# A change to a kernel

A Trainium2 kernel in Tile for eight cores. Each change is traced through the code before it is run; then its result is given, and at the end why.

## The inputs

From the reference program:

~~~python
kernel_name = 'mk_adj_preln_d1_adj_r2_b501fa'
_drawn_inputs = setup_float32
def setup_float32(seed: int=0):
    np.random.seed(seed)
    _w = jnp.asarray
    def _rec_inputs():
        import jax
        import jax.numpy as jnp
        _gk = jax.random.key(0)
        x = 7.22e-05 + 1 * jax.random.normal(jax.random.fold_in(_gk, 1), (4096, 512), jnp.float32)
        _w = (1.0 + jnp.arange(4096, dtype=jnp.float32)) ** (-0.5)
        _w = _w / _w.mean()
        _pij = jnp.clip(0.000488281 * _w[:, None] * _w[None, :], 0.0, 1.0)
        _a = jax.random.uniform(jax.random.fold_in(_gk, 2), (4096, 4096)) < _pij
        _af = _a.astype(jnp.float32)
        adj = _af
        return (x, adj)
    x, adj = _rec_inputs()
    def _L0_gnn_setup():
        import jax, jax.numpy as jnp
        import numpy as np
        N = 4096
        D = 512
        key = jax.random.key(0)
        ks = jax.random.split(key, 13)
        w_scale = 1.0 / np.sqrt(D)
        inp = {'query': jax.random.normal(ks[0], (N, D), dtype=jnp.float32), 'key': jax.random.normal(ks[1], (N, D), dtype=jnp.float32), 'value': jax.random.normal(ks[2], (N, D), dtype=jnp.float32), 'adj_matrix': jax.random.randint(ks[3], (N, N), 0, 2).astype(jnp.float32), 'Wq': jax.random.normal(ks[4], (D, D), dtype=jnp.float32) * w_scale, 'bq': jax.random.normal(ks[5], (D,), dtype=jnp.float32) * 0.01, 'Wk': jax.random.normal(ks[6], (D, D), dtype=jnp.float32) * w_scale, 'bk': jax.random.normal(ks[7], (D,), dtype=jnp.float32) * 0.01, 'Wv': jax.random.normal(ks[8], (D, D), dtype=jnp.float32) * w_scale, 'bv': jax.random.normal(ks[9], (D,), dtype=jnp.float32) * 0.01, 'Wm': jax.random.normal(ks[10], (D, D), dtype=jnp.float32) * w_scale, 'bm': jax.random.normal(ks[11], (D,), dtype=jnp.float32) * 0.01}
        return inp
    _L0_gnn_all = _L0_gnn_setup()
    _L0_gnn_in = {k: v for k, v in _L0_gnn_all.items() if k in ('key', 'value', 'Wq', 'bq', 'Wk', 'bk', 'Wv', 'bv', 'Wm', 'bm')}
    del _L0_gnn_all
    return {'x': x, 'adj': adj, 'L0_gnn_key': _L0_gnn_in['key'], 'L0_gnn_value': _L0_gnn_in['value'], 'L0_gnn_Wq': _L0_gnn_in['Wq'], 'L0_gnn_bq': _L0_gnn_in['bq'], 'L0_gnn_Wk': _L0_gnn_in['Wk'], 'L0_gnn_bk': _L0_gnn_in['bk'], 'L0_gnn_Wv': _L0_gnn_in['Wv'], 'L0_gnn_bv': _L0_gnn_in['bv'], 'L0_gnn_Wm': _L0_gnn_in['Wm'], 'L0_gnn_bm': _L0_gnn_in['bm']}
def setup_float32(seed=0):
    import zlib
    import numpy as np
    out = dict(_drawn_inputs(seed))
    spreads = {}
    factors = {'L0_gnn_bq': 62.074, 'L0_gnn_bk': 64.0, 'L0_gnn_bv': 7.201, 'L0_gnn_bm': 6.729}
    for name, (base, spread) in spreads.items():
        noise = np.random.default_rng([zlib.crc32(name.encode()), seed]).standard_normal(out[name].shape)
        drawn = base * np.exp(spread * noise) if base else spread * noise
        out[name] = jnp.asarray(drawn.astype(out[name].dtype))
    for name, factor in factors.items():
        out[name] = (out[name] * factor).astype(out[name].dtype)
    return out
def setup_inputs():
    return {k: jnp.asarray(v).astype(jnp.bfloat16) for k, v in setup_float32(0).items()}
~~~

## The kernel

This version passes the check below.

~~~python
from contextlib import ExitStack
import numpy as np
from concourse import mybir, bass
from concourse.masks import make_identity
BF = mybir.dt.bfloat16
F32 = mybir.dt.float32
I32 = mybir.dt.int32
ALU = mybir.AluOpType
ACT = mybir.ActivationFunctionType
AX = mybir.AxisListType
ENG = mybir.EngineType
N = 4096
D = 512
NT = 4
SC = 2e5 / 64.0
BIT30 = 0x40000000
BIGBITS = int(np.float32(2e14).view(np.int32))
GROUPS = [list(range(8))]
def input_shard_spec():
    ax = ("core_a", "core_b", "hbm")
    row = (ax, None)
    return {"x": row, "adj": row, "L0_gnn_key": row, "L0_gnn_value": row, "L0_gnn_Wm": row, "L0_gnn_bm": (ax,)}
def kernel(tc, ins, outs):
    nc = tc.nc
    x, adj, key, value = ins["x"], ins["adj"], ins["L0_gnn_key"], ins["L0_gnn_value"]
    Wq, Wk, Wv, Wm = (ins["L0_gnn_W" + c] for c in "qkvm")
    bq, bk, bv, bm = (ins["L0_gnn_b" + c] for c in "qkvm")
    out = outs[0]
    out_v = out[:, :].rearrange("(r t p) o -> t p r o", r=8, t=NT, p=128)
    with ExitStack() as es:
        pool = lambda name, bufs: es.enter_context(tc.sbuf_pool(name=name, bufs=bufs))
        ppool = lambda name, bufs: es.enter_context(tc.psum_pool(name=name, bufs=bufs))
        cst = pool("cst", 1)
        wp = pool("wp", 1)
        adjp = pool("adjp", 3)
        ttp = pool("ttp", 6)
        mkp = pool("mkp", 2)
        pp = pool("pp", 4)
        ptp = pool("ptp", 4)
        sm = pool("sm", 4)
        yp = pool("yp", 2)
        rcv = pool("rcv", 2)
        ps_s = ppool("ps_s", 2)
        ps_t = ppool("ps_t", 2)
        ps_y = ppool("ps_y", 2)
        def ctile(shape, dt, name):
            return cst.tile(shape, dt, name=name)
        wq = wp.tile([128, 4, D], BF, name="wq", tag="w0")
        wk = wp.tile([128, 4, D], BF, name="wk", tag="w1")
        wm = ctile([64, D], BF, "wm")
        xt = ctile([128, NT, D], BF, "xt")
        kin = wp.tile([128, 4, D], BF, name="kin", tag="w2")
        bqs = ctile([128, 4], BF, "bqs")
        bks = ctile([128, 4], BF, "bks")
        bvs = ctile([128, 4], BF, "bvs")
        bms = ctile([1, 64], BF, "bms")
        ident = ctile([128, 128], BF, "ident")
        ones = ctile([1, 128], BF, "ones")
        mhalf = ctile([128, NT], F32, "mhalf")
        adjt = {}
        for t in range(NT):
            adjt[t] = None
        def load_adj(t, eng):
            adjt[t] = adjp.tile([128, N], BF, name="adjt", tag="adjt")
            eng.dma_start(out=adjt[t][:], in_=adj[t * 128:(t + 1) * 128, :])
        kp = [ctile([128, 8, D], BF, "kp%d" % u) for u in range(4)]
        vp = [ctile([128, 8, D], BF, "vp%d" % u) for u in range(4)]
        bal = ctile([128, 8, 320], BF, "bal")
        kpay = [ctile([128, D], BF, "kpay%d" % u) for u in range(4)]
        vpay = [ctile([128, D], BF, "vpay%d" % u) for u in range(4)]
        bpay = ctile([128, 320], BF, "bpay")
        w4 = lambda w: w[:, :].rearrange("(p ob) i -> p ob i", ob=4)
        b4 = lambda b: b[:].rearrange("(p ob) -> p ob", ob=4)
        r4 = lambda a: a[:, :].rearrange("(t p) d -> p t d", p=128)
        with tc.manual_schedule(engines={ENG.PE, ENG.SP, ENG.Pool, ENG.Activation, ENG.DVE}):
            nc.sync.dma_start(out=wq[:, 0:2, :], in_=w4(Wq)[:, 0:2, :])
            nc.scalar.dma_start(out=wk[:, 0:2, :], in_=w4(Wk)[:, 0:2, :])
            nc.sync.dma_start(out=kin[:], in_=r4(key))
            nc.scalar.dma_start(out=xt[:, 0:2, :], in_=r4(x)[:, 0:2, :])
            nc.sync.dma_start(out=wq[:, 2:4, :], in_=w4(Wq)[:, 2:4, :])
            nc.scalar.dma_start(out=wk[:, 2:4, :], in_=w4(Wk)[:, 2:4, :])
            nc.sync.dma_start(out=xt[:, 2:4, :], in_=r4(x)[:, 2:4, :])
            nc.scalar.dma_start(out=bqs[:], in_=b4(bq))
            warm = ctile([128, D], BF, "warm")
            nc.vector.memset(warm[:], 0.0)
            make_identity(nc, ident[:])
            nc.vector.memset(ones[:], 1.0)
            nc.vector.memset(mhalf[:], -0.5)
            nc.vector.memset(bpay[:, 256:320], 0.0)
            psw_ = ps_s.tile([128, D], F32, name="pswarm", tag="pss")
            for i in range(9):
                nc.tensor.matmul(psw_[:], lhsT=warm[:, 0:128], rhs=warm[:], start=True, stop=True)
            st = ctile([128, NT, 6], F32, "st")
            mv = ctile([128, NT, 2], F32, "mv")
            ve = ctile([128, NT], F32, "ve")
            rstd = ctile([128, NT], F32, "rstd")
            nmr = ctile([128, NT], F32, "nmr")
            h = ctile([128, NT, D], BF, "h")
            hT = ctile([128, 4, NT * 128], BF, "hT")
            def ln_stats(t0):
                for t in (t0, t0 + 1):
                    nc.vector.bn_stats(out=st[:, t, :], in_=xt[:, t, :])
                for t in (t0, t0 + 1):
                    nc.vector.bn_aggr(out=mv[:, t, :], in_=st[:, t, :])
                sl = slice(t0, t0 + 2)
                nc.vector.tensor_scalar(out=ve[:, sl], in0=mv[:, sl, 1], scalar1=1e-5, scalar2=None, op0=ALU.add)
                nc.gpsimd.tensor_tensor(out=rstd[:, sl], in0=ve[:, sl], in1=mhalf[:, sl], op=ALU.pow)
            def ln_h(t0):
                sl = slice(t0, t0 + 2)
                nc.vector.scalar_tensor_tensor(out=nmr[:, sl], in0=mv[:, sl, 0], scalar=-1.0, in1=rstd[:, sl], op0=ALU.mult, op1=ALU.mult)
                for t in (t0, t0 + 1):
                    nc.scalar.activation(out=h[:, t, :], in_=xt[:, t, :], func=ACT.Relu, bias=nmr[:, t:t + 1], scale=rstd[:, t:t + 1])
            A = ctile([128, 4, D], BF, "A")
            qT = ctile([128, 4, NT * 128], BF, "qT")
            qb = ctile([128, 4], F32, "qb")
            qbs = ctile([128, 4], F32, "qbs")
            cc_ = ctile([128, 4], BF, "cc_")
            s_sb = ctile([128, NT], F32, "s_sb")
            c_sb = ctile([128, 1], F32, "c_sb")
            wmT = ctile([128, 4, 64], BF, "wmT")
            vcopy = nc.vector.tensor_copy
            acopy = nc.scalar.copy
            psA = {}
            def a_half(o):
                for ib in range(4):
                    if o == 0:
                        pl, tg = (ps_t, "pst") if ib < 2 else (ps_y, "psy")
                        psA[ib] = pl.tile([128, D], F32, name="psA", tag=tg)
                    for ob in (o, o + 1):
                        nc.tensor.matmul(psA[ib][:], lhsT=wq[:, ob, ib * 128:(ib + 1) * 128], rhs=wk[:, ob, :], start=ob == 0, stop=ob == 3)
                    if o == 2:
                        (vcopy if ib % 2 else acopy)(out=A[:, ib, :], in_=psA[ib][:])
            def key_T(u, evac):
                ps = ps_s.tile([128, 4, 128], BF, name="psk", tag="pss")
                for jb in range(4):
                    nc.tensor.transpose(ps[:, jb, :], kin[:, u, jb * 128:(jb + 1) * 128], ident[:])
                evac(out=kpay[u][:].rearrange("p (a b) -> p a b", a=4), in_=ps[:])
            def h_T(t, evac):
                ps = ps_s.tile([128, 4, 128], BF, name="psh", tag="pss")
                for ib in range(4):
                    nc.tensor.transpose(ps[:, ib, :], h[:, t, ib * 128:(ib + 1) * 128], ident[:])
                evac(out=hT[:, :, t * 128:(t + 1) * 128], in_=ps[:])
            def small_cols():
                pc = ps_y.tile([128, 9], F32, name="pc", tag="psy")
                for g, (w, b) in enumerate(((wk, bqs), (wq, bks))):
                    for ib in range(4):
                        for ob in range(4):
                            nc.tensor.matmul(pc[:, g * 4 + ib:g * 4 + ib + 1], lhsT=w[:, ob, ib * 128:(ib + 1) * 128], rhs=b[:, ob:ob + 1], start=ob == 0, stop=ob == 3)
                for ob in range(4):
                    nc.tensor.matmul(pc[:, 8:9], lhsT=bqs[:, ob:ob + 1].to_broadcast([128, 128]), rhs=bks[:, ob:ob + 1], start=ob == 0, stop=ob == 3)
                nc.vector.tensor_copy(out=qb[:], in_=pc[:, 0:4])
                nc.vector.tensor_scalar(out=qbs[:], in0=qb[:], scalar1=SC, scalar2=None, op0=ALU.mult)
                nc.vector.tensor_copy(out=cc_[:], in_=pc[:, 4:8])
                nc.vector.tensor_copy(out=c_sb[:], in_=pc[:, 8:9])
            def q_T():
                for jb in range(4):
                    ps = ps_t.tile([128, D], F32, name="psq", tag="pst")
                    for ib in range(4):
                        nc.tensor.matmul(ps[:], lhsT=A[:, ib, jb * 128:(jb + 1) * 128], rhs=hT[:, ib, :], start=ib == 0, stop=ib == 3)
                    if jb % 2:
                        nc.vector.tensor_scalar(out=qT[:, jb, :], in0=ps[:], scalar1=qb[:, jb:jb + 1], scalar2=SC, op0=ALU.add, op1=ALU.mult)
                    else:
                        nc.scalar.activation(out=qT[:, jb, :], in_=ps[:], func=ACT.Identity, bias=qbs[:, jb:jb + 1], scale=SC)
            def s_cols():
                psn = ps_y.tile([128, NT], F32, name="psn", tag="psy")
                for t in range(NT):
                    for ib in range(4):
                        nc.tensor.matmul(psn[:, t:t + 1], lhsT=hT[:, ib, t * 128:(t + 1) * 128], rhs=cc_[:, ib:ib + 1], start=ib == 0, stop=ib == 3)
                nc.vector.tensor_scalar(out=s_sb[:], in0=psn[:], scalar1=c_sb[:], scalar2=SC, op0=ALU.add, op1=ALU.mult)
            def b_slice():
                ps = ps_t.tile([128, 4, 64], BF, name="psw", tag="pst")
                for eb in range(4):
                    nc.tensor.transpose(ps[:, eb, :], wm[:].rearrange("p (e f) -> p f e", f=4)[:, eb, :], ident[0:64, 0:64])
                acopy(out=wmT[:], in_=ps[:])
                psb = ps_t.tile([128, 4, 64], F32, name="psB", tag="pst")
                for db in range(4):
                    for eb in range(4):
                        nc.tensor.matmul(psb[:, db, :], lhsT=wv[:, eb, db * 128:(db + 1) * 128], rhs=wmT[:, eb, :], start=eb == 0, stop=eb == 3)
                pcr = ps_y.tile([1, 64], F32, name="pcr", tag="psy")
                for eb in range(4):
                    nc.tensor.matmul(pcr[:], lhsT=bvs[:, eb:eb + 1], rhs=wmT[:, eb, :], start=eb == 0, stop=eb == 3)
                acopy(out=bpay[:, 0:256].rearrange("p (a b) -> p a b", a=4), in_=psb[:])
                nc.vector.tensor_tensor(out=bpay[0:1, 256:320], in0=pcr[:], in1=bms[:], op=ALU.add)
            def val_T(mb):
                ps = ps_t.tile([128, 4, 128], BF, name="psv", tag="pst")
                for db in range(4):
                    nc.tensor.transpose(ps[:, db, :], vin[:, mb, db * 128:(db + 1) * 128], ident[:])
                acopy(out=valT[:, :, mb * 128:(mb + 1) * 128], in_=ps[:])
            def v_block(mb):
                ps = ps_t.tile([128, 8, 64], F32, name="psV", tag="pst")
                for db in range(4):
                    nc.tensor.matmul(ps[:], lhsT=valT[:, db, mb * 128:(mb + 1) * 128], rhs=bal[:, :, db * 64:(db + 1) * 64], start=db == 0, stop=False)
                nc.tensor.matmul(ps[:], lhsT=ones[:], rhs=bal[0:1, :, 256:320], start=False, stop=True)
                acopy(out=vpay[mb][:].rearrange("p (a b) -> p a b", a=8), in_=ps[:])
            tts, mxs, nms, prs, rss, ypss, pts = {}, {}, {}, {}, {}, {}, {}
            def S(t, u):
                ps = ps_s.tile([128, 1024], F32, name="pss", tag="pss")
                for hf in range(2):
                    for jb in range(4):
                        nc.tensor.matmul(ps[:, hf * 512:(hf + 1) * 512], lhsT=qT[:, jb, t * 128:(t + 1) * 128], rhs=kp[u][:, hf * 4:hf * 4 + 4, jb * 128:(jb + 1) * 128], start=jb == 0, stop=jb == 3)
                tt = ttp.tile([128, 1024], F32, name="tt", tag="tt")
                tts[t, u] = tt
                if u == 0:
                    mxs[t] = sm.tile([128, 4], F32, name="mx", tag="mx")
                av = adjt[t][:].rearrange("p (r u c) -> p r u c", r=8, u=4)[:, :, u, :]
                nc.vector.scalar_tensor_tensor(out=tt[:].rearrange("p (r c) -> p r c", r=8), in0=ps[:].rearrange("p (r c) -> p r c", r=8), scalar=s_sb[:, t:t + 1], in1=av, op0=ALU.add, op1=ALU.mult)
                mk = mkp.tile([128, 1024], F32, name="mk", tag="mk")
                nc.vector.tensor_scalar(out=mk[:].bitcast(I32), in0=tt[:].bitcast(I32), scalar1=BIT30, scalar2=BIGBITS, op0=ALU.bitwise_and, op1=ALU.bitwise_xor)
                nc.vector.tensor_tensor_reduce(out=tt[:], in0=tt[:], in1=mk[:], scale=0.5e-5, scalar=-3.0e38, op0=ALU.subtract, op1=ALU.max, accum_out=mxs[t][:, u:u + 1])
                if u == 3:
                    nms[t] = sm.tile([128, 1], F32, name="nm", tag="nm")
                    nc.vector.tensor_reduce(out=nms[t][:], in_=mxs[t][:], axis=AX.X, op=ALU.max, negate=True)
                    rss[t] = sm.tile([128, 4], F32, name="rs", tag="rs")
            def E(t, w):
                p = pp.tile([128, 1024], BF, name="p", tag="p")
                prs[t, w] = p
                nc.scalar.activation(out=p[:], in_=tts[t, w][:], func=ACT.Exp, bias=nms[t][:], scale=1.0, accum_out=rss[t][:, w:w + 1])
            def T(t, u, evac=None):
                ps = ps_t.tile([128, 8, 128], BF, name="psp", tag="pst")
                for b in range(8):
                    nc.tensor.transpose(ps[:, b, :], prs[t, u][:, b * 128:(b + 1) * 128], ident[:])
                pt = ptp.tile([128, 8, 128], BF, name="pt", tag="pt")
                pts[t, u] = pt
                (evac or acopy)(out=pt[:], in_=ps[:])
            def PV(t, u, c0=0, c1=D):
                if u == 0:
                    ypss[t, c0] = ps_y.tile([128, c1 - c0], F32, name="yps", tag="psy")
                for b in range(8):
                    nc.tensor.matmul(ypss[t, c0][:], lhsT=pts[t, u][:, b, :], rhs=vp[u][:, b, c0:c1], start=u == 0 and b == 0, stop=u == 3 and b == 7)
            def recip(t):
                ssum = sm.tile([128, 1], F32, name="ssum", tag="ssum")
                nc.vector.reduce_sum(out=ssum[:], in_=rss[t][:], axis=AX.X)
                r = sm.tile([128, 1], F32, name="r", tag="r")
                nc.vector.reciprocal(out=r[:], in_=ssum[:])
                return r
            def F(t):
                r = recip(t)
                mine = yp.tile([128, D], BF, name="mine", tag="mine")
                nc.vector.scalar_tensor_tensor(out=mine[:], in0=ypss[t, 0][:], scalar=r[:], in1=xt[:, t, :], op0=ALU.mult, op1=ALU.add)
                every = rcv.tile([128, 8, D], BF, name="every", tag="every")
                with tc.collective(replica_groups=GROUPS, shared_outs=[every[:]], sems=1) as cc:
                    (recv,) = cc.sems
                    cc.remote_dma_broadcast_einops(every[:], mine[:], remote_sem=recv, repeat="R p f -> S p R f")
                    cc.wait_inc(recv, 16, acquire=[every[:]])
                nc.sync.dma_start(out=out_v[t], in_=every[:])
            with tc.collective(replica_groups=GROUPS, shared_outs=[k[:] for k in kp + vp] + [bal[:]], sems=9) as cc:
                def send(dst, src, i):
                    cc.remote_dma_broadcast_einops(dst[:], src[:], remote_sem=cc.sems[i], repeat="R p f -> S p R f")
                    cc.wait_inc(cc.sems[i], 16, acquire=[dst[:]])
                a_half(0)
                ln_stats(0)
                key_T(0, acopy)
                key_T(1, acopy)
                key_T(2, acopy)
                key_T(3, acopy)
                ln_h(0)
                wv = wp.tile([128, 4, D], BF, name="wv", tag="w2")
                nc.sync.dma_start(out=wv[:], in_=w4(Wv))
                nc.sync.dma_start(out=wm[:], in_=Wm[:, :])
                nc.scalar.dma_start(out=bks[:], in_=b4(bk))
                nc.scalar.dma_start(out=bvs[:], in_=b4(bv))
                nc.scalar.dma_start(out=bms[:], in_=bm[:].rearrange("(a o) -> a o", a=1))
                send(kp[0], kpay[0], 0)
                send(kp[1], kpay[1], 1)
                h_T(0, acopy)
                h_T(1, acopy)
                ln_stats(2)
                a_half(2)
                load_adj(0, nc.sync)
                small_cols()
                vin = wp.tile([128, 4, D], BF, name="vin", tag="w1")
                valT = wp.tile([128, 4, D], BF, name="valT", tag="w0")
                nc.sync.dma_start(out=vin[:], in_=r4(value))
                ln_h(2)
                h_T(2, vcopy)
                h_T(3, acopy)
                q_T()
                s_cols()
                b_slice()
                send(bal, bpay, 4)
                send(kp[2], kpay[2], 2)
                send(kp[3], kpay[3], 3)
                S(0, 0)
                load_adj(1, nc.sync)
                S(0, 1)
                for u in range(4):
                    val_T(u)
                for u in range(4):
                    v_block(u)
                    send(vp[u], vpay[u], 5 + u)
                S(0, 2)
                S(0, 3)
            load_adj(2, nc.sync)
            S(1, 0)
            E(0, 0)
            E(0, 1)
            S(1, 1)
            T(0, 0)
            E(0, 2)
            load_adj(3, nc.sync)
            S(1, 2)
            T(0, 1)
            E(0, 3)
            PV(0, 0)
            S(1, 3)
            T(0, 2)
            PV(0, 1)
            S(2, 0)
            T(0, 3)
            E(1, 0)
            PV(0, 2)
            S(2, 1)
            E(1, 1)
            PV(0, 3)
            F(0)
            T(1, 0)
            E(1, 2)
            S(2, 2)
            T(1, 1)
            E(1, 3)
            PV(1, 0)
            S(2, 3)
            T(1, 2)
            PV(1, 1)
            S(3, 0)
            T(1, 3)
            E(2, 0)
            PV(1, 2)
            S(3, 1)
            E(2, 1)
            PV(1, 3)
            F(1)
            T(2, 0)
            E(2, 2)
            S(3, 2)
            T(2, 1)
            E(2, 3)
            PV(2, 0)
            S(3, 3)
            T(2, 2)
            PV(2, 1)
            T(2, 3)
            E(3, 0)
            PV(2, 2)
            PV(2, 3)
            E(3, 1)
            E(3, 2)
            E(3, 3)
            F(2)
            every = rcv.tile([128, 2, 8, 256], BF, name="every", tag="every")
            with tc.collective(replica_groups=GROUPS, shared_outs=[every[:]], sems=2) as cc:
                T(3, 0, vcopy)
                T(3, 1, vcopy)
                PV(3, 0, 0, 256)
                T(3, 2, vcopy)
                PV(3, 1, 0, 256)
                T(3, 3, vcopy)
                PV(3, 2, 0, 256)
                PV(3, 3, 0, 256)
                r = recip(3)
                mine = yp.tile([128, 2, 256], BF, name="mine", tag="mine")
                for c in range(2):
                    c0, c1 = c * 256, c * 256 + 256
                    if c:
                        for u in range(4):
                            PV(3, u, c0, c1)
                    nc.vector.scalar_tensor_tensor(out=mine[:, c, :], in0=ypss[3, c0][:], scalar=r[:], in1=xt[:, 3, c0:c1], op0=ALU.mult, op1=ALU.add)
                    cc.remote_dma_broadcast_einops(every[:, c], mine[:, c, :], remote_sem=cc.sems[c], repeat="R p f -> S p R f")
                    cc.wait_inc(cc.sems[c], 16, acquire=[every[:, c]])
                    nc.sync.dma_start(out=out_v[3][:, :, c0:c1], in_=every[:, c])
~~~

## The check

Each version is built for the chip and then run in the instruction-level simulator with its race detector on. The run must end, and the outputs must be finite and agree with the reference within bounds. A version can fail by a data race, a semaphore race, a deadlock, NaN or inf, wrong values, a read of memory that it has not written, or a refusal by the build. The simulator fills memory that was never written with NaN and refuses most reads of bytes that still belong to an earlier tile. Tile gives a tile its slot at its first write; tiles of one tag take their slots in the order in which the code first writes them, while other ready work may be reordered; a deadlock over slots is found when the kernel is built. The race detector takes semaphore waits and drains, with what follows from them, as order. Queue order serves between TensorE's matmuls and transposes, except in the row-tile case below; on another engine it does not order a compute instruction's write after an earlier compute instruction's read, whatever the distance. It also counts as data races, when nothing orders them, two engines on one PSUM bank and 32-partition quadrant, reads included; two matmuls from different row tiles of one tiling mode into one bank and quadrant; and two Pool instructions in which different Q7 cores both read or both write the same 16 partitions, the cores being counted from each operand's start partition. A wait on an engine's compute instruction covers its earlier compute instructions. Most reads of SBUF or PSUM bytes last written under another tensor's name are refused, padding included.

## Change 1, to the kernel above

~~~diff
--- before.py
+++ after.py
@@ -73,22 +73,28 @@
         b4 = lambda b: b[:].rearrange("(p ob) -> p ob", ob=4)
         r4 = lambda a: a[:, :].rearrange("(t p) d -> p t d", p=128)
         with tc.manual_schedule(engines={ENG.PE, ENG.SP, ENG.Pool, ENG.Activation, ENG.DVE}):
+            wv = wp.tile([128, 4, D], BF, name="wv", tag="w3")
             nc.sync.dma_start(out=wq[:, 0:2, :], in_=w4(Wq)[:, 0:2, :])
             nc.scalar.dma_start(out=wk[:, 0:2, :], in_=w4(Wk)[:, 0:2, :])
-            nc.sync.dma_start(out=kin[:], in_=r4(key))
-            nc.scalar.dma_start(out=xt[:, 0:2, :], in_=r4(x)[:, 0:2, :])
+            nc.sync.dma_start(out=xt[:, 0:2, :], in_=r4(x)[:, 0:2, :])
+            nc.scalar.dma_start(out=kin[:], in_=r4(key))
             nc.sync.dma_start(out=wq[:, 2:4, :], in_=w4(Wq)[:, 2:4, :])
             nc.scalar.dma_start(out=wk[:, 2:4, :], in_=w4(Wk)[:, 2:4, :])
             nc.sync.dma_start(out=xt[:, 2:4, :], in_=r4(x)[:, 2:4, :])
-            nc.scalar.dma_start(out=bqs[:], in_=b4(bq))
+            nc.sync.dma_start(out=wv[:], in_=w4(Wv))
+            nc.sync.dma_start(out=wm[:], in_=Wm[:, :])
             warm = ctile([128, D], BF, "warm")
             nc.vector.memset(warm[:], 0.0)
             make_identity(nc, ident[:])
+            nc.gpsimd.dma_start(out=bqs[:], in_=b4(bq))
+            nc.gpsimd.dma_start(out=bks[:], in_=b4(bk))
+            nc.gpsimd.dma_start(out=bvs[:], in_=b4(bv))
+            nc.gpsimd.dma_start(out=bms[:], in_=bm[:].rearrange("(a o) -> a o", a=1))
             nc.vector.memset(ones[:], 1.0)
             nc.vector.memset(mhalf[:], -0.5)
             nc.vector.memset(bpay[:, 256:320], 0.0)
             psw_ = ps_s.tile([128, D], F32, name="pswarm", tag="pss")
-            for i in range(9):
+            for i in range(7):
                 nc.tensor.matmul(psw_[:], lhsT=warm[:, 0:128], rhs=warm[:], start=True, stop=True)
             st = ctile([128, NT, 6], F32, "st")
             mv = ctile([128, NT, 2], F32, "mv")
@@ -252,45 +258,40 @@
                 key_T(0, acopy)
                 key_T(1, acopy)
                 key_T(2, acopy)
+                ln_h(0)
                 key_T(3, acopy)
-                ln_h(0)
-                wv = wp.tile([128, 4, D], BF, name="wv", tag="w2")
-                nc.sync.dma_start(out=wv[:], in_=w4(Wv))
-                nc.sync.dma_start(out=wm[:], in_=Wm[:, :])
-                nc.scalar.dma_start(out=bks[:], in_=b4(bk))
-                nc.scalar.dma_start(out=bvs[:], in_=b4(bv))
-                nc.scalar.dma_start(out=bms[:], in_=bm[:].rearrange("(a o) -> a o", a=1))
                 send(kp[0], kpay[0], 0)
-                send(kp[1], kpay[1], 1)
-                h_T(0, acopy)
-                h_T(1, acopy)
+                a_half(2)
                 ln_stats(2)
-                a_half(2)
-                load_adj(0, nc.sync)
+                h_T(0, vcopy)
+                h_T(1, vcopy)
+                ln_h(2)
                 small_cols()
                 vin = wp.tile([128, 4, D], BF, name="vin", tag="w1")
                 valT = wp.tile([128, 4, D], BF, name="valT", tag="w0")
                 nc.sync.dma_start(out=vin[:], in_=r4(value))
-                ln_h(2)
+                load_adj(0, nc.sync)
+                b_slice()
                 h_T(2, vcopy)
                 h_T(3, acopy)
+                send(bal, bpay, 4)
+                send(kp[1], kpay[1], 1)
+                send(kp[2], kpay[2], 2)
+                send(kp[3], kpay[3], 3)
+                load_adj(1, nc.gpsimd)
                 q_T()
                 s_cols()
-                b_slice()
-                send(bal, bpay, 4)
-                send(kp[2], kpay[2], 2)
-                send(kp[3], kpay[3], 3)
                 S(0, 0)
-                load_adj(1, nc.sync)
-                S(0, 1)
                 for u in range(4):
                     val_T(u)
                 for u in range(4):
                     v_block(u)
                     send(vp[u], vpay[u], 5 + u)
+                    if u == 1:
+                        load_adj(2, nc.gpsimd)
+                S(0, 1)
                 S(0, 2)
                 S(0, 3)
-            load_adj(2, nc.sync)
             S(1, 0)
             E(0, 0)
             E(0, 1)
~~~

### Trace

1. The hunks, in order.
 - Setup: `wv` is created at the top under a new tag, `w3`. The `kin` load moves to the scalar queue and the `xt[:, 0:2]` load to sync. The `wv` and `wm` loads move up on sync. The `bqs`, `bks`, `bvs` and `bms` loads move to gpsimd. Warm matmuls go from 9 to 7, on tag `pss`.
 - Collective body: `ln_h(0)` moves before `key_T(3)`, and the late `wv` on `w2` and its loads are removed. `a_half(2)` moves before `ln_stats(2)` and the `h_T` pair, whose evacuations become `vcopy`. `ln_h(2)` moves before `small_cols`, and `b_slice` before `h_T(2)` (tags `pst`, `psy`).
 - Sends become kp0, bal, kp1, kp2, kp3, on the same semaphore indices.
 - `load_adj(1)` and `load_adj(2)` move to gpsimd, the latter inside the v loop at `u == 1`. `S(0, 1)` moves after that loop.

2. Space: does `w3` fit? It adds 4·512·2 = 4096 bytes per partition. Small tiles are rounded up to 32 bytes.
 - Constants: wm 1024, xt 4096, bqs/bks/bvs 96, bms 128, ident 256, ones 256, mhalf 32 make 5888.
 - kp and vp take 65536, for 71424. bal 5120, kpay and vpay 8192, bpay 640, for 85376.
 - warm 1024, st 96, mv/ve/rstd/nmr 128, for 86624. h, hT, A, qT 16384, for 103008. qb, qbs, cc_, s_sb, c_sb 160 and wmT 512, for 103680.
 - wp has four tags, 16384, for 120064. adjp 24576, for 144640. ttp 24576, for 169216. mkp 8192, for 177408. pp and ptp 16384, for 193792.
 - sm: five tags × 4 × 32 = 640, for 194432. yp 2048, for 196480. rcv 16384, for 212864.
 - The Trainium skill's SBUF page gives 224 − 16, about 208 KiB usable, which is 212992 bytes. The total is under by 128 bytes. It fits by this count, but any small reservation beyond the descriptor scratch could exceed the margin. None is printed.

3. Does the `wp` slot rotation still hold? `w2` now carries only `kin`, and `w3` only `wv`, so neither waits. `vin` on `w1` follows `wk`, whose last readers are `a_half(2)` and `small_cols`; both stand above the `vin` load. `valT` on `w0` follows `wq`, read last in `small_cols`; its first write is the copy in `val_T(0)`, later still. No earlier instruction needs `vin` or `valT`.

4. Is each moved bias load before its first read, under the same name? `bqs` and `bks` are read in `small_cols`, `bvs` and `bms` in `b_slice`. All four gpsimd loads precede them and fill the same tiles: `b4` yields [128, 4] for a [128, 4] tile, and `bm` is the 64-element shard for a [1, 64] tile. Plain SBUF loads from Pool are legal and cast nothing. Different queues give no order, but Tile attaches completion waits to readers through the tiles. `wm` and `wv` get the same treatment before `b_slice`.

5. PSUM `pss`, two slots: pswarm, psk0, psk1, psk2, psk3, psh0, psh1, psh2, psh3, then the scores.
 - psk2 needs psk0's `acopy`; psk3 needs psk1's.
 - ScalarE runs copy 0, copy 1, copy 2, two Relus, copy 3. The Relus need `nmr` and `rstd`, which need the `xt` load, DVE statistics and the Pool `pow`; none of those needs psk3.
 - psh0 needs psk2 copied. psh1 needs psk3's copy, behind the Relus, which do not depend on psh1.
 - psh2 needs psh0's `vcopy`, and psh3 psh1's; both are on DVE ahead of `small_cols`. No ring forms.

6. PSUM `pst` and `psy`: psA[0], psA[1] take `pst` and psA[2], psA[3] `psy` during `a_half(0)`, and stay open while `key_T` runs on `pss`. Each psA has its own bank, so the second accumulation half keeps its partial sum: `start=ob == 0` fires once per bank.
 - `a_half(2)` closes and copies them with ScalarE on ib 0 and 2, DVE on 1 and 3. Then pc takes a `psy` slot, psw and psB the two `pst` slots, and pcr the other `psy` slot.
 - psq 0 needs psw copied by `acopy(out=wmT...)`; psq 1 needs psB copied into `bpay`. psn needs pc read out by DVE. All of these precede their users in program order.
 - Banks: `ps_s` 2×2, `ps_t` 2, `ps_y` 2, eight in total, unchanged.

7. Could the early `b_slice` stall a queue for ever? PE waits for `wm`, then for `wmT`. ScalarE reaches that copy after `ln_h(2)`, whose Relus need `ln_stats(2)` and its Pool `pow`.
 - That `pow` follows `send(kp[0])` on Pool. Even if the receive wait sits on Pool, it needs only kp0 from each core, whose payload comes from `key_T(0)`, upstream of everything here. Which engine holds `wait_inc` is not shown.

8. Sends: do indices or payloads cross? `send(bal, bpay, 4)` follows `b_slice`, which writes columns 0–255 by ScalarE and row 0 of 256–319 by DVE; the earlier memset fills the remaining rows. kp1, kp2, kp3 keep semaphores 1, 2, 3, and vp keeps 5 to 8, so each semaphore still has one broadcast and one wait of 16. The order is identical on all eight cores, and no payload depends on a later send. No transposing DMA is present to meet the remote writes.

9. Adjacency: `adjt` has 3 slots. Tiles 0, 1, 2 take fresh ones, so neither Pool-issued load waits for release or blocks the vp sends behind it. Tile 3 stays on sync and waits for `S(0, 3)`'s reads; `S(0, 3)` still precedes it. `S(1, 0)` reads tile 1 and `S(2, 0)` tile 2 after their loads. Each load is 128 rows of 8192 bytes, small in descriptors.

10. The moved `S(0, 1)`: by trips, `S(0, 0)` creates `mxs[0]`, then `val_T` 0–3 and `v_block` 0–3 use `pst`, `valT`, `bal` and `vpay`, then S 1, 2, 3 write columns 1, 2, 3 of `mxs[0]`. tt reaches four by `S(0, 3)` and five by `S(1, 0)`, below six, before `E(0, 0)`. `psV` shares no tag with the scores. `v_block(0)` needs `bal` received, sent before kp1.

11. Values: `h_T(0)` and `h_T(1)` copied by DVE carry the same bf16 data, PSUM to SBUF, which is legal for VectorE. The seven warm matmuls feed no reader. `q_T` reads all of `hT` after four transposes. The mathematics is unchanged.

12. Weighing: dependencies, slots and semaphores close, and no stale read appears. The riskiest new access is `nc.sync.dma_start(out=wv[:], in_=w4(Wv))` into the fresh `w3` slot; step 2 closes it at 212864 of 212992 bytes. The residual risk is a build refusal over space. The forecast is a pass.

Verdict before the run: it passes the check (chance of passing: 71 in 100).

### Result

The version was refused by the build.

~~~text
ValueError: Not enough space for pool "rcv" with 16 kb per partition, max_allocated=0 in MemoryType.SB. There was 15.96875 kb per partition left
Pool allocated at kernel.py:39
~~~

## Trying a fix

The message says that pool "rcv" needs 16 kb per partition and 15.96875 kb is left: 16384 bytes against 16352, so 32 are missing. The pools before "rcv" come to 196480 bytes as recounted from the tile shapes, which puts the limit at 212832, 160 bytes under the 212992 assumed in step 2. What takes those 160 bytes is not shown. The line that sets it off is the new `wv` under `tag="w3"`: a fourth 4096-byte slot in `wp`, where `wv` used to share `w2` with `kin`. A repair has to free at least 32 bytes; this one keeps `w3` for the early `wv` load. `warm` holds 1024 bytes in `cst` although only the opening matmuls read it; `mine` has the same size and is first written in `F(0)`, so the two can share slots.

~~~diff
--- before.py
+++ after.py
@@ -84,5 +84,5 @@
             nc.sync.dma_start(out=wv[:], in_=w4(Wv))
             nc.sync.dma_start(out=wm[:], in_=Wm[:, :])
-            warm = ctile([128, D], BF, "warm")
+            warm = yp.tile([128, D], BF, name="warm", tag="mine")
             nc.vector.memset(warm[:], 0.0)
             make_identity(nc, ident[:])
~~~

`cst` shrinks by 1024 bytes and `yp` stays at two slots of 1024, so the total falls to 211840 against 212832, 992 spare. `warm` takes one slot and is released after seven matmuls, long before `F(0)` writes `mine`; every later `mine` is wholly written before its broadcast. No wait can close a ring there. The remaining risk is a fault in the reordered sends and loads that the build refusal hid; the trace's slot and queue steps make that unlikely. Chance of passing: 85 in 100.

The patched version passed the check.

The run confirms that the build now finds room and that the check passes; the patched version was not run on a chip. The patch cures the fault and keeps `w3` and every moved line. It gives up only a private buffer for `warm`. A slot of `tag="p"` could have served too. One forecast phrase is false: "every later `mine` is wholly written before its broadcast". The last `mine` goes out in two halves, each written before its own broadcast.

## Why change 1 failed

Without `offset=`, every tag of a pool costs `bufs` slots of its largest tile for as long as the pool is open, and all open pools together must fit the partition. Here `wp` has `bufs=1` and stays open for the whole kernel. The Trainium skill's SBUF page gives the usable size only as about 208 KiB. Before the change, `wv` reused the slot of `kin` under `tag="w2"` once the key transposes had read it, so it cost no space of its own.

On a chip. The build refuses this version, so no program exists and nothing reaches a chip.

The trace in hindsight. Step 2 went wrong at its close: "The total is under by 128 bytes. It fits by this count". Its sum of 212864 recounts correctly from the printed shapes. What was assumed is that exactly 212992 bytes are available, though the page cited gives an approximate size. The step itself noted that a small reservation could exceed the margin, then passed on because "None is printed"; an approximate limit cannot close a 128-byte margin. The diff did show 4096 bytes spent on `w3`, so the earlier pass gave no cover.

Step 12 repeated the error by letting "step 2 closes it". Step 7 left open whether the receive wait sits on Pool: by default `cc.wait_inc` executes nothing and holds no engine, so that worry falls away. The patched version's pass shows no second fault behind the refusal.

To carry over. When a change adds a tag, a slot or a larger tile in a nearly full SBUF, as when a tile leaves a shared tag for its own, add up the bytes, and treat a remainder of a few hundred bytes under the "≈208 KiB" figure as unproven.
